# A change to a kernel

A Trainium2 kernel in Tile for eight cores. Each change is traced through the code before it is run; then its result is given, and at the end why.

## The inputs

From the reference program:

~~~python
kernel_name = 'mk_flamingo_gated_d1_seqx_r4_59b707'
~~~

The reference program's inputs, by name, type and shape, before any split over the cores:

~~~text
x: bfloat16 [4, 512, 256]
ctx_1024: bfloat16 [4, 512, 256]
g_xattn: bfloat16 [1]
g_ffn: bfloat16 [1]
L0_xattn_wq: bfloat16 [256, 256]
L0_xattn_bq: bfloat16 [256]
L0_xattn_wk: bfloat16 [256, 256]
L0_xattn_bk: bfloat16 [256]
L0_xattn_wv: bfloat16 [256, 256]
L0_xattn_bv: bfloat16 [256]
L0_ffn_Wq: bfloat16 [256, 256]
L0_ffn_Wk_c: bfloat16 [256, 64]
L0_ffn_Wv_c: bfloat16 [256, 64]
L0_ffn_Wk: bfloat16 [64, 256]
L0_ffn_Wv: bfloat16 [64, 256]
L0_ffn_Wo: bfloat16 [256, 256]
L0_ffn_W_shared_in: bfloat16 [256, 1024]
L0_ffn_W_shared_out: bfloat16 [512, 256]
L0_ffn_W1_shared: bfloat16 [256, 1024]
L0_ffn_W2_experts: bfloat16 [8, 512, 256]
L0_ffn_Wg_gate: bfloat16 [256, 2]
L0_ffn_We_gate: bfloat16 [256, 8]
L0_ffn_group_bias: bfloat16 [2]
L0_ffn_expert_bias: bfloat16 [8]
L0_ffn_norm1_w: bfloat16 [256]
L0_ffn_norm2_w: bfloat16 [256]
~~~

## The kernel

This version passes the check below.

~~~python
import numpy as np
import ml_dtypes
import concourse.bass as bass
import concourse.tile as tile
from concourse.masks import make_identity
from concourse import mybir
from concourse.libnrt import (
    PhysicalAddress,
    get_dma_mask_from_physical,
    logical_to_physical_core_id,
)
from concourse.kernels.custom_comms.operand import DstId, remote_transfer
F32 = mybir.dt.float32
F16 = mybir.dt.float16
BF = mybir.dt.bfloat16
AF = mybir.ActivationFunctionType
OP = mybir.AluOpType
AX = mybir.AxisListType
BATCH = ("core_a", "core_b")
def input_shard_spec():
    return {
        "x": (BATCH, "hbm", None),
        "ctx_1024": (BATCH, None, None),
    }
def _tables():
    ident = np.eye(128)
    mask = np.zeros((128, 4, 128), np.float32)
    for h in range(8):
        mask[h * 16:(h + 1) * 16, h % 4, :] = 1
    p = np.arange(128) % 16
    inv = 1.0 / 10000.0 ** (np.arange(0, 16, 2, dtype=np.float32) / 16)
    ang = np.arange(512, dtype=np.float32)[None, :] * inv[p // 2][:, None].astype(np.float32)
    rope = np.stack([np.cos(ang), np.sin(ang)], 1).reshape(128, 2, 2, 256)
    rope = np.ascontiguousarray(rope.transpose(2, 0, 1, 3)).astype(np.float32)
    return ident, mask, rope
def _engines(mask, n, skip=0):
    es = [e for e in range(16) if mask >> e & 1 and not skip >> e & 1][:n]
    assert len(es) == n
    return sum(1 << e for e in es)
SHIFT1 = 10.0
SHIFT2 = 40.0
SUM_MAX = 1e25
class Kern:
    def __init__(self, tc, ins, outs):
        self.tc, self.nc, self.ins, self.outs = tc, tc.nc, ins, outs
    def load(self):
        nc, ins, cp = self.nc, self.ins, self.cp
        _, mask, rope = _tables()
        t = lambda shape, dt, name: cp.tile(shape, dt, name=name)
        I = lambda k: ins["L0_xattn_" + k]
        Fn = lambda k: ins["L0_ffn_" + k]
        bc = lambda ap, n: ap[:].rearrange("(o n) -> o n", o=1).broadcast_to([128, n])
        rows = lambda ap: ap[:, :].rearrange("(c p) o -> p c o", p=128)
        self.x_bf = t([128, 2, 256], BF, "x_bf")
        nc.sync.dma_start(out=self.x_bf[:], in_=ins["x"][0].rearrange("(c p) d -> p c d", p=128))
        self.wnat = {k: t([128, 2, 256], BF, "n" + k) for k in ("wk", "wq", "wv")}
        nc.scalar.dma_start(out=self.wnat["wk"][:], in_=rows(I("wk")))
        nc.sync.dma_start(out=self.wnat["wq"][:], in_=rows(I("wq")))
        self.ctx = t([128, 4, 256], BF, "ctx")
        nc.sync.dma_start(out=self.ctx[:], in_=ins["ctx_1024"][0].rearrange("(c p) d -> p c d", p=128))
        self.bias = t([128, 3, 256], BF, "bias")
        nc.sync.dma_start(out=self.bias[:, 1, :], in_=bc(I("bk"), 256))
        nc.sync.dma_start(out=self.bias[:, 0, :], in_=bc(I("bq"), 256))
        self.mask = t([128, 4, 128], F16, "mask")
        nc.sync.dma_start(out=self.mask[:], in_=nc.inline_tensor(mask.astype(np.float16), name="hmask")[:])
        nc.sync.dma_start(out=self.wnat["wv"][:], in_=rows(I("wv")))
        nc.sync.dma_start(out=self.bias[:, 2, :], in_=bc(I("bv"), 256))
        self.warm = t([128, 1], F32, "warm")
        nc.vector.memset(self.warm[:], 0.0)
        nc.scalar.activation(self.warm[:], self.warm[:], AF.Exp)
        self.ident = t([128, 128], BF, "ident")
        make_identity(nc, self.ident[:])
        self.identh = t([128, 128], F16, "identh")
        nc.gpsimd.tensor_copy(self.identh[:], self.ident[:])
        self.eps = t([128, 1], F32, "eps")
        nc.vector.memset(self.eps[:], 1e-6)
        self.mhalf = t([128, 2], F32, "mhalf")
        nc.gpsimd.memset(self.mhalf[:], -0.5)
        self.avg = t([128, 1], BF, "avg")
        nc.vector.memset(self.avg[:], 1.0 / 128)
        self.idle = t([128, 512], BF, "idle")
        nc.vector.memset(self.idle[:], 0.0)
        self.keep_warm(6)
        self.one = t([128, 1], BF, "one")
        nc.vector.memset(self.one[:], 1.0)
        self.g = t([128, 2], BF, "g")
        self.tg = t([128, 2], F32, "tg")
    def load_late(self):
        nc, ins, cp = self.nc, self.ins, self.cp
        rope = _tables()[2]
        t = lambda shape, dt, name: cp.tile(shape, dt, name=name)
        Fn = lambda k: ins["L0_ffn_" + k]
        bc = lambda ap, n: ap[:].rearrange("(o n) -> o n", o=1).broadcast_to([128, n])
        rows = lambda ap: ap[:, :].rearrange("(c p) o -> p c o", p=128)
        self.Wc = t([128, 2, 128], BF, "Wc")
        nc.sync.dma_start(out=self.Wc[:, :, 0:64], in_=rows(Fn("Wk_c")))
        nc.sync.dma_start(out=self.Wc[:, :, 64:128], in_=rows(Fn("Wv_c")))
        self.Wkv = t([128, 256], BF, "Wkv")
        nc.sync.dma_start(out=self.Wkv[0:64, :], in_=Fn("Wk")[:, :])
        nc.sync.dma_start(out=self.Wkv[64:128, :], in_=Fn("Wv")[:, :])
        self.Wq = t([128, 2, 256], BF, "Wq")
        nc.sync.dma_start(out=self.Wq[:], in_=rows(Fn("Wq")))
        self.rope = t([128, 2, 256], F32, "rope")
        half = nc.sync.partition_id() % 2
        rt = nc.inline_tensor(rope, name="ropetab")
        nc.sync.dma_start(out=self.rope[:], in_=rt[bass.ds(half, 1)].rearrange("o p a t -> (o p) a t"))
        self.Wo = t([128, 2, 256], BF, "Wo")
        nc.sync.dma_start(out=self.Wo[:], in_=rows(Fn("Wo")))
        nc.gpsimd.dma_start(out=self.g[:, 0:1], in_=bc(ins["g_xattn"], 1))
        nc.gpsimd.dma_start(out=self.g[:, 1:2], in_=bc(ins["g_ffn"], 1))
        self.n1 = t([128, 256], BF, "n1")
        nc.gpsimd.dma_start(out=self.n1[:], in_=bc(Fn("norm1_w"), 256))
        self.n2 = t([128, 256], BF, "n2")
        nc.gpsimd.dma_start(out=self.n2[:], in_=bc(Fn("norm2_w"), 256))
        self.Wg = t([128, 2, 10], BF, "Wg")
        nc.gpsimd.dma_start(out=self.Wg[:, :, 0:2], in_=rows(Fn("Wg_gate")))
        nc.gpsimd.dma_start(out=self.Wg[:, :, 2:10], in_=rows(Fn("We_gate")))
        self.gb = t([128, 10], BF, "gb")
        nc.gpsimd.dma_start(out=self.gb[:, 0:2], in_=bc(Fn("group_bias"), 2))
        nc.gpsimd.dma_start(out=self.gb[:, 2:10], in_=bc(Fn("expert_bias"), 8))
        self.W1 = t([128, 2, 1024], BF, "W1")
        nc.sync.dma_start(out=self.W1[:], in_=rows(Fn("W1_shared")))
        self.Ws = t([128, 2, 1024], BF, "Ws")
        nc.sync.dma_start(out=self.Ws[:], in_=rows(Fn("W_shared_in")))
        self.Wso = t([128, 4, 256], BF, "Wso")
        nc.sync.dma_start(out=self.Wso[:], in_=rows(Fn("W_shared_out")))
        self.W2 = t([128, 8, 4, 256], BF, "W2")
        for j in range(4):
            nc.sync.dma_start(
                out=self.W2[:, 2 * j:2 * j + 2], in_=Fn("W2_experts")[2 * j:2 * j + 2].rearrange("e (c p) d -> p e c d", p=128))
    def evac(self, eng, dst, src, scale=1.0):
        nc = self.nc
        if eng == "act":
            nc.scalar.activation(dst, src, AF.Copy, scale=scale)
        elif scale == 1.0:
            nc.vector.tensor_copy(dst, src)
        else:
            nc.vector.tensor_scalar(dst, src, scale, None, op0=OP.mult)
    def wtile(self, shape, dt, name):
        return self.wp.tile(shape, dt, name=name, tag="w")
    def stile(self, shape, dt, name):
        return self.scp.tile(shape, dt, name=name, tag="s")
    def ftile(self, shape, dt, name):
        return self.fp.tile(shape, dt, name=name, tag="f")
    def otile(self, shape, dt, name):
        return self.op.tile(shape, dt, name=name, tag="o")
    def transpose2(self, dst, src, eng, ps=None):
        nc = self.nc
        if ps is None:
            ps = self.wtile([128, 2, 128], F16, "tps")
        for c in range(2):
            nc.tensor.transpose(ps[:, c, :], src[:, c * 128:(c + 1) * 128], self.identh[:])
        self.evac(eng, dst, ps[:])
    def qblocks(self, dst, qT, grp):
        src = qT.rearrange("p (o t) -> p o t", o=1).broadcast_to([128, 4, 128])
        self.nc.vector.tensor_tensor(dst[:, grp], src, self.mask[:], op=OP.mult)
    def keep_warm(self, n):
        ps = self.wtile([128, 512], F32, "warm_ps")
        for _ in range(n):
            self.nc.tensor.matmul(ps[:], lhsT=self.idle[:, 0:128], rhs=self.idle[:], start=True, stop=True)
    def S(self, i):
        nc = self.nc
        qblk, grp, kt, _, _, _, shift = self.steps[i]
        s = self.stile([128, 8, 128], F32, "s_ps")
        for a in range(2):
            r = slice(64 * a, 64 * a + 64)
            nc.tensor.matmul(s[:, 4 * a:4 * a + 4, :], lhsT=kt()[r], rhs=qblk()[r, grp, :, :], start=True, stop=True)
        p = self.pp.tile([128, 8, 128], BF, name="p_sb")
        self.exp = nc.scalar.activation(p[:], s[:], AF.Exp, bias=-shift).ins
        self.probs[i] = p
    def P(self, i):
        nc = self.nc
        _, grp, _, v, o_ps, first, _ = self.steps[i]
        p = self.probs.pop(i)
        for h in range(8):
            nc.tensor.matmul(o_ps()[:, grp * 8 + h, :], lhsT=p[:, h, :], rhs=v()[:, grp * 8 + h, :],
                             start=first and h == 0, stop=True, skip_group_check=True)
    def normalized(self, o, o_ps, grp, slot):
        nc = self.nc
        rc = self.rcs[:, slot, grp * 8:grp * 8 + 8].rearrange("p (h o) -> p h o", o=1)
        nc.vector.reciprocal(rc, o_ps[:, grp * 8:grp * 8 + 8, 16:17])
        nc.vector.tensor_tensor(o.rearrange("p (h e) -> p h e", h=8), o_ps[:, grp * 8:grp * 8 + 8, 0:16],
                                rc.broadcast_to([128, 8, 16]), op=OP.mult)
    def start(self):
        tc, nc = self.tc, self.nc
        t = lambda shape, dt, name: self.cp.tile(shape, dt, name=name)
        self.rcs = t([128, 4, 16], F32, "rcs")
        st = t([128, 2, 6], F32, "bst")
        mv = t([128, 2, 2], F32, "bmv")
        rs = t([128, 2], F32, "brs")
        for qt in range(2):
            nc.vector.bn_stats(st[:, qt, :], self.x_bf[:, qt, :])
        for qt in range(2):
            nc.vector.bn_aggr(mv[:, qt, :], st[:, qt, :])
        nc.vector.tensor_scalar(rs[:], mv[:, :, 1], 1e-5, None, op0=OP.add)
        self.pow0 = nc.gpsimd.tensor_tensor(rs[:], rs[:], self.mhalf[:], op=OP.pow).ins
        wT = {}
        wT["wk"] = self.wtrans("wk", self.wtile, "dve")
        wT["wq"] = self.wtrans("wq", self.wtile, "act")
        ctxT = [t([128, 2, 256], BF, "ctxT%d" % i) for i in range(2)]
        xn = [t([128, 256], F16, "xn%d" % i) for i in range(2)]
        xnT = [t([128, 2, 128], F16, "xnT%d" % i) for i in range(2)]
        def context(half):
            ps = self.stile([128, 2, 256], BF, "cps")
            for ic in range(2):
                for c in range(2):
                    nc.tensor.transpose(ps[:, ic, c * 128:(c + 1) * 128],
                                        self.ctx[:, 2 * half + c, ic * 128:(ic + 1) * 128], self.ident[:])
            self.evac("act", ctxT[half][:], ps[:])
        for qt in range(2):
            nc.vector.tensor_scalar(xn[qt][:], self.x_bf[:, qt, :], mv[:, qt, 0:1], rs[:, qt:qt + 1],
                                    op0=OP.subtract, op1=OP.mult)
        context(0)
        self.transpose2(xnT[0][:], xn[0][:], "dve", self.otile([128, 2, 128], F16, "xps"))
        bps = self.wtile([128, 4], F32, "bps")
        bcol = t([128, 4], F32, "bcol")
        for j in range(4):
            nc.tensor.matmul(bps[:, j:j + 1], lhsT=self.bias[:, j // 2, (j % 2) * 128:(j % 2 + 1) * 128], rhs=self.avg[:],
                             start=True, stop=True, skip_group_check=True)
        nc.vector.tensor_copy(bcol[:], bps[:])
        context(1)
        kT = [t([128, 512], F16, "kT%d" % g) for g in range(2)]
        qT = [[t([128, 128], F16, "qT%d%d" % (g, i)) for i in range(2)] for g in range(2)]
        self.qblk = [[t([128, 2, 4, 128], F16, "qblk%d%d" % (a, i)) for i in range(2)] for a in range(2)]
        self.kT1 = kT
        self.v1 = [t([128, 16, 17], BF, "v%d" % c) for c in range(4)]
        for c in range(4):
            nc.gpsimd.memset(self.v1[c][:, :, 16:17], 1.0)
        for qt in range(2):
            nc.gpsimd.memset(self.vv[qt][0][:, :, 16:17], 1.0)
        def queries(grp, qt):
            ps = self.wtile([128, 128], F32, "pq")
            for ic in range(2):
                nc.tensor.matmul(ps[:], lhsT=wT["wq"][:, ic, grp * 128:(grp + 1) * 128], rhs=xnT[qt][:, ic, :],
                                 start=(ic == 0), stop=(ic == 1))
            nc.vector.tensor_scalar(qT[grp][qt][:], ps[:], bcol[:, grp:grp + 1], 0.25, op0=OP.add, op1=OP.mult)
            self.qblocks(self.qblk[0][qt], qT[grp][qt][:], grp)
        def keys(grp, half, eng):
            ps = self.wtile([128, 256], F32, "pk")
            for ic in range(2):
                nc.tensor.matmul(ps[:], lhsT=wT["wk"][:, ic, grp * 128:(grp + 1) * 128], rhs=ctxT[half][:, ic, :],
                                 start=(ic == 0), stop=(ic == 1))
            dst, b = kT[grp][:, half * 256:(half + 1) * 256], bcol[:, 2 + grp:3 + grp]
            if eng == "act":
                nc.scalar.activation(dst, ps[:], AF.Identity, bias=b)
            else:
                nc.vector.tensor_scalar(dst, ps[:], b, None, op0=OP.add)
        def values(c):
            ps = self.wtile([128, 256], F32, "pv")
            for ic in range(2):
                nc.tensor.matmul(ps[:], lhsT=ctxT[c // 2][:, ic, (c % 2) * 128:(c % 2 + 1) * 128], rhs=wT["wv"][:, ic, :],
                                 start=(ic == 0), stop=(ic == 1))
            nc.vector.tensor_tensor(self.v1[c][:, :, 0:16], ps[:].rearrange("p (h e) -> p h e", h=16),
                                    self.bias[:, 2, :].rearrange("p (h e) -> p h e", h=16), op=OP.add)
        queries(0, 0)
        keys(0, 0, "act")
        keys(0, 1, "dve")
        self.S(0)
        self.S(1)
        queries(1, 0)
        self.S(2)
        keys(1, 0, "dve")
        keys(1, 1, "dve")
        wT["wv"] = self.wtrans("wv", self.otile, "dve")
        self.S(3)
        values(0)
        values(1)
        self.P(0)
        self.S(4)
        values(2)
        values(3)
        self.P(1)
        self.S(5)
        self.P(2)
        self.P(3)
        self.transpose2(xnT[1][:], xn[1][:], "dve")
        queries(0, 1)
        queries(1, 1)
    def wtrans(self, k, pool, eng):
        nc = self.nc
        ps = pool([128, 2, 256], BF, "wps")
        for oc in range(2):
            for ic in range(2):
                nc.tensor.transpose(ps[:, ic, oc * 128:(oc + 1) * 128],
                                    self.wnat[k][:, oc, ic * 128:(ic + 1) * 128], self.ident[:])
        w = self.cp.tile([128, 2, 256], BF, name="T" + k)
        self.evac(eng, w[:], ps[:])
        return w
    def compose(self):
        nc = self.nc
        with self.tc.issue_after(self.exp):
            nc.scalar.activation(self.tg[:], self.g[:], AF.Tanh)
        t = lambda shape, dt, name: self.cp.tile(shape, dt, name=name)
        pair = lambda ap: ap.rearrange("p (a two) -> p a two", two=2)
        ps = self.wtile([128, 2, 128], BF, "pwc")
        for ic in range(2):
            nc.tensor.transpose(ps[:, ic, :], self.Wc[:, ic, :], self.ident[:])
        WcT = t([128, 2, 128], BF, "WcT")
        nc.vector.tensor_copy(WcT[:], ps[:])
        yield
        self.Wkr = t([128, 2, 2, 256], F16, "Wkr")
        self.Wvf = t([128, 2, 256], F16, "Wvf")
        for ic in range(2):
            ps = self.wtile([128, 256], F32, "pwk")
            nc.tensor.matmul(ps[:], lhsT=WcT[0:64, ic, :], rhs=self.Wkv[0:64, :], start=True, stop=True)
            nc.vector.tensor_copy(self.Wkr[:, ic, 0, :], ps[:])
            d, s = pair(self.Wkr[:, ic, 1, :]), pair(self.Wkr[:, ic, 0, :])
            nc.gpsimd.tensor_scalar(d[:, :, 0], s[:, :, 1], -1.0, None, op0=OP.mult)
            nc.gpsimd.tensor_copy(d[:, :, 1], s[:, :, 0])
            ps = self.wtile([128, 256], F32, "pwv")
            nc.tensor.matmul(ps[:], lhsT=WcT[64:128, ic, :], rhs=self.Wkv[64:128, :], start=True, stop=True)
            nc.vector.tensor_copy(self.Wvf[:, ic, :], ps[:])
            yield
        self.Wqr = t([128, 2, 2, 256], BF, "Wqr")
        with self.tc.issue_after(self.pow0):
            for ic in range(2):
                nc.gpsimd.tensor_scalar(self.Wqr[:, ic, 0, :], self.Wq[:, ic, :], 0.25, None, op0=OP.mult)
                d, s = pair(self.Wqr[:, ic, 1, :]), pair(self.Wqr[:, ic, 0, :])
                nc.gpsimd.tensor_scalar(d[:, :, 0], s[:, :, 1], -1.0, None, op0=OP.mult)
                nc.gpsimd.tensor_copy(d[:, :, 1], s[:, :, 0])
            self.n2g = t([128, 256], F32, "n2g")
            nc.gpsimd.tensor_scalar(self.n2g[:], self.n2[:], self.tg[:, 1:2], None, op0=OP.mult)
    def middle(self, qt, exchange=True):
        nc, sp = self.nc, self.sp
        ev = "act" if qt else "dve"
        x1 = self.x1[qt]
        st = sp.tile([128, 2, 6], F32, name="cst")
        o = sp.tile([128, 256], F32, name="o_sb")
        for grp in range(2):
            gs = slice(grp * 128, (grp + 1) * 128)
            self.normalized(o[:, gs], self.o1[qt], grp, qt)
            nc.vector.scalar_tensor_tensor(x1[:, gs], o[:, gs], self.tg[:, 0:1], self.x_bf[:, qt, gs], op0=OP.mult, op1=OP.add)
            nc.vector.bn_stats(st[:, grp, :], x1[:, gs])
            if grp == 0:
                yield
        mv = sp.tile([128, 2], F32, name="cmv")
        nc.vector.bn_aggr(mv[:], st[:])
        rs = sp.tile([128, 1], F32, name="crs")
        nc.vector.tensor_scalar(rs[:], mv[:, 1:2], 1e-5, None, op0=OP.add)
        nc.gpsimd.tensor_tensor(rs[:], rs[:], self.mhalf[:, 0:1], op=OP.pow)
        srch = sp.tile([128, 256], F16, name="srch")
        nc.vector.tensor_scalar(srch[:], x1[:], mv[:, 0:1], rs[:], op0=OP.subtract, op1=OP.mult)
        yield
        srcT = sp.tile([128, 2, 128], F16, name="srcT")
        self.transpose2(srcT[:], srch[:], "dve")
        yield
        rt = self.rope[:, :, qt * 128:(qt + 1) * 128]
        kown, vown = self.kk[qt][0], self.vv[qt][0]
        for grp in range(2):
            self.rotated(kown[:, grp, :], self.Wkr, srcT, rt, grp)
        ps = self.wtile([128, 256], F32, "pv2")
        for ic in range(2):
            nc.tensor.matmul(ps[:], lhsT=srcT[:, ic, :], rhs=self.Wvf[:, ic, :], start=(ic == 0), stop=(ic == 1))
        self.evac(ev, vown[:, :, 0:16], ps[:].rearrange("p (h e) -> p h e", h=16))
        if exchange:
            self.send([qt], self.cc.sems[qt])
        yield
        q2T = sp.tile([128, 2, 128], F16, name="q2T")
        for grp in range(2):
            self.rotated(q2T[:, grp, :], self.Wqr, srcT, rt, grp)
            self.qblocks(self.qblk[1][qt], q2T[:, grp, :], grp)
        nc.gpsimd.tensor_scalar(self.src[qt][:], x1[:], mv[:, 0:1], rs[:], op0=OP.subtract, op1=OP.mult)
    def rotated(self, dst, w, srcT, rt, grp):
        nc = self.nc
        ps = self.wtile([128, 2, 128], F32, "prot")
        for a in range(2):
            for ic in range(2):
                nc.tensor.matmul(ps[:, a, :], lhsT=w[:, ic, a, grp * 128:(grp + 1) * 128], rhs=srcT[:, ic, :],
                                 start=(ic == 0), stop=(ic == 1), skip_group_check=True)
        m = self.sp.tile([128, 2, 128], F16, name="rot")
        nc.vector.tensor_tensor(m[:], ps[:], rt, op=OP.mult)
        nc.vector.tensor_tensor(dst, m[:, 0, :], m[:, 1, :], op=OP.add)
    def arms(self):
        for arm in self.tc.SwitchCoreId([mybir.EngineType.Pool], n=256):
            par = arm.node_id_4 & 1
            phys = [logical_to_physical_core_id(arm.logical - arm.logical % 8 + r, par, trn_type="TRN2") for r in range(8)]
            yield arm, phys, arm.logical % 8
    def send(self, qts, sem):
        cc = self.cc
        for arm, phys, me in self.arms():
            pa = PhysicalAddress.from_phys(phys[me ^ 1])
            mask = get_dma_mask_from_physical(phys[me], phys[me ^ 1])
            to = [DstId(rid=arm.pa.rid, pnc=pa.pnc)]
            m1 = _engines(mask, 8)
            m2 = _engines(mask, 8, m1)
            for qt in qts:
                (kown, koth), (vown, voth) = self.kk[qt], self.vv[qt]
                cc.remote_dma_fused([
                    remote_transfer(dst_ids=to, dma_engine_mask=m1, remote_sem=sem.sem, src=kown[:], dst=koth[:]),
                    remote_transfer(dst_ids=to, dma_engine_mask=m2, remote_sem=sem.sem, src=vown[:], dst=voth[:]),
                ])
        cc.wait_inc(sem, 16 * len(qts), acquire=[a for qt in qts for a in (self.kk[qt][1][:], self.vv[qt][1][:])])
    def rms_scale(self, u, name, eng):
        nc, sp = self.nc, self.sp
        junk = sp.tile([128, 256], BF, name="junk")
        ss = sp.tile([128, 1], F32, name="ss" + name)
        if eng == "act":
            nc.scalar.activation(junk[:], u, AF.Square, scale=1.0 / 16, accum_out=ss[:])
        else:
            nc.vector.scalar_tensor_tensor(junk[:], u, 1.0 / 256, u, op0=OP.mult, op1=OP.mult, accum_out=ss[:])
        rs = sp.tile([128, 1], F32, name="rr" + name)
        nc.vector.tensor_scalar(rs[:], ss[:], 1e-6, None, op0=OP.add)
        nc.gpsimd.tensor_tensor(rs[:], rs[:], self.mhalf[:, 0:1], op=OP.pow)
        return rs
    def hidden(self, w, fT, name, qt):
        nc = self.nc
        tile = self.wtile if self.fp is None else self.ftile
        ps = [tile([128, 4, 128], F32, name + "ab"[a]) for a in range(2)]
        for a in range(2):
            for c in range(4):
                for ic in range(2):
                    nc.tensor.matmul(ps[a][:, c, :], lhsT=w[:, ic, a * 512 + c * 128:a * 512 + (c + 1) * 128],
                                     rhs=fT[:, ic, :], start=(ic == 0), stop=(ic == 1), skip_group_check=True)
        return ps
    def swiglu(self, ps, name, pool):
        nc, sp = self.nc, self.sp
        th = sp.tile([128, 4, 128], F32, name="th")
        self.tanh = nc.scalar.activation(th[:], ps[0][:, :, :], AF.Tanh, scale=0.5).ins
        h = sp.tile([128, 4, 128], BF, name="hT" + name)
        u = sp.tile([128, 4, 128], F32, name="su")
        nc.vector.scalar_tensor_tensor(u[:], th[:], 1.0, ps[0][:, :, :], op0=OP.add, op1=OP.mult)
        if pool:
            bb = sp.tile([128, 4, 128], F32, name="bb")
            nc.scalar.activation(bb[:], ps[1][:, :, :], AF.Copy, scale=0.5)
            nc.gpsimd.tensor_tensor(h[:], u[:], bb[:], op=OP.mult)
        else:
            nc.vector.scalar_tensor_tensor(h[:], u[:], 0.5, ps[1][:, :, :], op0=OP.mult, op1=OP.mult)
        return h
    def gates(self, fT, tile):
        nc, sp = self.nc, self.sp
        ps = tile([128, 10], F32, "pg")
        for ic in range(2):
            nc.tensor.matmul(ps[:], lhsT=fT[:, ic, :], rhs=self.Wg[:, ic, :], start=(ic == 0), stop=(ic == 1))
        lg = sp.tile([128, 10], F32, name="lg")
        nc.vector.tensor_tensor(lg[:], ps[:], self.gb[:], op=OP.add)
        yield
        ng = sp.tile([128, 1], F32, name="ng")
        nc.vector.tensor_reduce(ng[:], lg[:, 0:2], axis=AX.X, op=OP.max, negate=True)
        pen = sp.tile([128, 2], F32, name="pen")
        nc.vector.tensor_scalar(pen[:, 0:1], lg[:, 0:1], lg[:, 1:2], -1e30, op0=OP.is_lt, op1=OP.mult)
        nc.vector.tensor_scalar(pen[:, 1:2], lg[:, 0:1], lg[:, 1:2], -1e30, op0=OP.is_ge, op1=OP.mult)
        eg = sp.tile([128, 2], F32, name="eg")
        sg = sp.tile([128, 1], F32, name="sg")
        nc.scalar.activation(eg[:], lg[:, 0:2], AF.Exp, bias=ng[:], accum_out=sg[:])
        le = sp.tile([128, 2, 4], F32, name="le")
        nc.vector.tensor_tensor(le[:], lg[:, 2:10].rearrange("p (a b) -> p a b", a=2),
                                pen[:].rearrange("p (a o) -> p a o", o=1).broadcast_to([128, 2, 4]), op=OP.add)
        lef = le[:].rearrange("p a b -> p (a b)")
        yield
        m8 = sp.tile([128, 8], F32, name="m8")
        nc.vector.max(m8[:], lef)
        yield
        ne = sp.tile([128, 1], F32, name="ne")
        nc.vector.tensor_scalar(ne[:], m8[:, 0:1], -1.0, None, op0=OP.mult)
        nc.vector.memset(m8[:, 2:8], 3e38)
        ee = sp.tile([128, 8], F32, name="ee")
        se = sp.tile([128, 1], F32, name="se")
        nc.scalar.activation(ee[:], lef, AF.Exp, bias=ne[:], accum_out=se[:])
        rep = sp.tile([128, 8], F32, name="rep")
        nc.vector.match_replace(out=rep[:], in_to_replace=m8[:], in_values=lef, imm_value=3.3e38)
        yield
        den = sp.tile([128, 1], F32, name="den")
        nc.vector.tensor_tensor(den[:], sg[:], se[:], op=OP.mult)
        nc.vector.reciprocal(den[:], den[:])
        keep = sp.tile([128, 8], F32, name="keep")
        nc.vector.scalar_tensor_tensor(keep[:], rep[:], 3.2e38, ee[:], op0=OP.is_ge, op1=OP.mult)
        yield
        w = sp.tile([128, 8], F32, name="wexp")
        nc.vector.tensor_scalar(w[:], keep[:], den[:], None, op0=OP.mult)
        self.wexp = w
    def ffn(self, qt):
        nc, sp = self.nc, self.sp
        ev = "act" if qt else "dve"
        tile = self.wtile
        sa = sp.tile([128, 256], F16, name="sa")
        for grp in range(2):
            self.normalized(sa[:, grp * 128:(grp + 1) * 128], self.o2[qt], grp, 2 + qt)
            yield
        saT = sp.tile([128, 2, 128], F16, name="saT")
        self.transpose2(saT[:], sa[:], ev, tile([128, 2, 128], F16, "tps"))
        yield
        ps = tile([128, 256], F32, "po")
        for ic in range(2):
            nc.tensor.matmul(ps[:], lhsT=saT[:, ic, :], rhs=self.Wo[:, ic, :], start=(ic == 0), stop=(ic == 1))
        u = sp.tile([128, 256], F32, name="u1")
        nc.vector.tensor_tensor(u[:], ps[:], self.src[qt][:], op=OP.add)
        yield
        rs = self.rms_scale(u[:], "a", ev)
        f = sp.tile([128, 256], F16, name="f16")
        nc.vector.scalar_tensor_tensor(f[:], u[:], rs[:], self.n1[:], op0=OP.mult, op1=OP.mult)
        fT = sp.tile([128, 2, 128], F16, name="fT")
        self.transpose2(fT[:], f[:], ev, tile([128, 2, 128], F16, "tps"))
        yield
        for _ in self.gates(fT, tile):
            pass
        w = self.wexp
        h = self.swiglu(self.hidden(self.W1, fT, "h1", qt), "r", False)
        yield
        sh = self.swiglu(self.hidden(self.Ws, fT, "h2", qt), "s", True)
        if qt == 1:
            dm = sp.tile([128, 1], F32, name="dm")
            with self.tc.issue_after(self.tanh):
                nc.scalar.activation(dm[:], self.eps[:], AF.Sqrt)
        yield
        ps = (self.otile if qt else self.wtile)([128, 256], F32, "psh")
        nc.tensor.matmul(ps[:], lhsT=self.identh[:], rhs=f[:], start=True, stop=False)
        acc = sp.tile([128, 256], F32, name="acc")
        first = True
        for b in range(4):
            ep = self.ftile([128, 2, 256], F32, "pe")[:, :, :]
            for c in range(4):
                nc.tensor.matmul(ep, lhsT=h[:, c, :], rhs=self.W2[:, 2 * b:2 * b + 2, c, :], start=(c == 0), stop=(c == 3))
            ys = []
            for j in range(2):
                e = 2 * b + j
                if b % 2 == 0:
                    y = sp.tile([128, 256], F16, name="ye%d" % j)
                    nc.scalar.activation(y[:], ep[:, j, :], AF.Copy, scale=w[:, e:e + 1])
                    ys.append(y)
                elif first:
                    first = False
                    nc.vector.tensor_scalar(acc[:], ep[:, j, :], w[:, e:e + 1], None, op0=OP.mult)
                else:
                    nc.vector.scalar_tensor_tensor(acc[:], ep[:, j, :], w[:, e:e + 1], acc[:], op0=OP.mult, op1=OP.add)
            if b % 2 == 0:
                held = ys
            else:
                for y in held:
                    nc.tensor.matmul(ps[:], lhsT=self.identh[:], rhs=y[:], start=False, stop=False)
            yield
        for c in range(4):
            nc.tensor.matmul(ps[:], lhsT=sh[:, c, :], rhs=self.Wso[:, c, :], start=False, stop=(c == 3))
        nc.vector.tensor_tensor(acc[:], ps[:], acc[:], op=OP.add)
        if qt == 0:
            rs = self.rms_scale(acc[:], "b", "dve")
        else:
            ss = sp.tile([128, 1], F32, name="ssb1")
            junk = sp.tile([128, 256], BF, name="junk")
            nc.scalar.activation(junk[:], acc[:], AF.Square, scale=1.0 / 16, accum_out=ss[:])
            sq = sp.tile([128, 1], F32, name="sqb")
            nc.scalar.activation(sq[:], ss[:], AF.Sqrt, bias=self.eps[:])
            rs = sp.tile([128, 1], F32, name="rsb")
            nc.vector.reciprocal(rs[:], sq[:])
        z = sp.tile([128, 256], F32, name="z")
        nc.vector.tensor_tensor(z[:], acc[:], self.n2g[:], op=OP.mult)
        yield
        nc.vector.scalar_tensor_tensor(self.yout[qt][:], z[:], rs[:], self.x1[qt][:], op0=OP.mult, op1=OP.add)
    def gather(self, sems, every, eng):
        tc, nc, cc = self.tc, self.nc, self.cc
        for arm, phys, me in self.arms():
            pa = PhysicalAddress.from_phys(phys[0])
            mask = _engines(get_dma_mask_from_physical(phys[me], phys[0]), 8)
            for qt in range(2):
                cc.remote_dma(every[qt][:, me], self.yout[qt][:], remote_sem=sems[qt], pid=pa.pnc,
                              routing_id=arm.pa.rid, dma_engine_mask=mask)
            if me == 0:
                for qt in range(2):
                    cc.wait_inc(sems[qt], 64, acquire=[every[qt][:]])
        out = self.outs[0][:, :, :].rearrange("a b d -> (a b d)").rearrange("(r c p d) -> c p r d", r=8, c=2, p=128)
        with tc.If(nc.partition_id() == 0):
            for qt in range(2):
                eng.dma_start(out=out[qt], in_=every[qt][:])
    def check_sums(self):
        nc, cc = self.nc, self.cc
        t = lambda shape, dt, name: self.cp.tile(shape, dt, name=name)
        rcs = self.rcs[:].rearrange("p a b -> p (a b)")
        ok = t([128, 64], F32, "ok")
        nc.vector.tensor_scalar(ok[:], rcs, 1.0 / SUM_MAX, None, op0=OP.is_ge)
        both = t([128, 64], F32, "okboth")
        cnt = t([128, 1], F32, "okcnt")
        nc.vector.scalar_tensor_tensor(both[:], rcs, SUM_MAX, ok[:], op0=OP.is_le, op1=OP.mult, accum_out=cnt[:])
        cntb = t([128, 1], BF, "okcntb")
        nc.vector.tensor_copy(cntb[:], cnt[:])
        ps = self.wtile([1, 1], F32, "okps")
        nc.tensor.matmul(ps[:], lhsT=cntb[:], rhs=self.one[:], start=True, stop=True)
        mine = t([1, 16], F32, "okmine")
        nc.vector.tensor_copy(mine[:], ps[:].broadcast_to([1, 16]))
        cc.remote_dma_broadcast_einops(self.okall[:], mine[:], remote_sem=cc.sems[4], repeat="R p f -> S p R f")
    def redo_if_unsafe(self):
        nc, tc, cc = self.nc, self.tc, self.cc
        t = lambda shape, dt, name: self.cp.tile(shape, dt, name=name)
        cc.wait_inc(cc.sems[4], 16, acquire=[self.okall[:]])
        tot = t([1, 1], F32, "oktot")
        nc.vector.tensor_reduce(tot[:], self.okall[:, :, 0], axis=AX.X, op=OP.add)
        bad = t([1, 1], mybir.dt.int32, "bad")
        nc.vector.tensor_scalar(bad[:], tot[:], 8 * 128 * 64 - 0.5, None, op0=OP.is_lt)
        rv = nc.values_load(bad[0:1, 0:1], min_val=0, max_val=1)
        with tc.If(rv > 0):
            self.redo()
    def attend_exact(self, qblk, kts, vts):
        nc, sp = self.nc, self.sp
        o_ps = self.otile([128, 16, 17], F32, "o_ps")
        for h in range(16):
            s = self.ftile([128, 512], F32, "sx")
            for j, kt in enumerate(kts):
                r = slice(h % 8 // 4 * 64, h % 8 // 4 * 64 + 64)
                nc.tensor.matmul(s[:, j * 128:(j + 1) * 128], lhsT=qblk[r, h // 8, h % 4, :],
                                 rhs=kt[h // 8][r], start=(j == 0), stop=(j == 3), skip_group_check=True)
            mx = sp.tile([128, 1], F32, name="mx")
            nc.vector.tensor_reduce(mx[:], s[:], axis=AX.X, op=OP.max, negate=True)
            p = sp.tile([128, 512], BF, name="px")
            nc.scalar.activation(p[:], s[:], AF.Exp, bias=mx[:])
            pt = self.wtile([128, 4, 128], BF, "ptx")
            for j in range(4):
                nc.tensor.transpose(pt[:, j, :], p[:, j * 128:(j + 1) * 128], self.ident[:])
            ptb = sp.tile([128, 4, 128], BF, name="ptx_sb")
            nc.vector.tensor_copy(ptb[:], pt[:])
            for j in range(4):
                nc.tensor.matmul(o_ps[:, h, :], lhsT=ptb[:, j, :], rhs=vts[j][:, h, :],
                                 start=(j == 0), stop=(j == 3), skip_group_check=True)
        return o_ps
    def redo(self):
        cc = self.cc
        chunk = lambda g, c: self.kT1[g][:, c * 128:(c + 1) * 128]
        for qt in range(2):
            self.o1[qt] = self.attend_exact(self.qblk[0][qt], [[chunk(g, c) for g in range(2)] for c in range(4)], self.v1)
            for _ in self.middle(qt, False):
                pass
        self.send([0, 1], cc.sems[5])
        kts = [[self.kk[q][o][:, g, :] for g in range(2)] for o in range(2) for q in range(2)]
        vts = [self.vv[q][o] for o in range(2) for q in range(2)]
        for qt in range(2):
            self.o2[qt] = self.attend_exact(self.qblk[1][qt], kts, vts)
            for _ in self.ffn(qt):
                pass
        self.gather([cc.sems[6], cc.sems[7]], self.every[2:4], self.nc.gpsimd)
    def run(self):
        nc = self.nc
        t = lambda shape, dt, name: self.cp.tile(shape, dt, name=name)
        self.x1 = [t([128, 256], F32, "x1_%d" % i) for i in range(2)]
        self.src = [t([128, 256], F32, "src%d" % i) for i in range(2)]
        self.o1, self.o2, self.probs, self.steps = {}, {}, {}, []
        def acc(store, qt):
            def get():
                if qt not in store:
                    store[qt] = self.otile([128, 16, 17], F32, "o_ps")
                return store[qt]
            return get
        for qt in range(2):
            for grp in range(2):
                for c in range(4):
                    self.steps.append((lambda qt=qt: self.qblk[0][qt], grp,
                                       lambda grp=grp, c=c: self.kT1[grp][:, c * 128:(c + 1) * 128],
                                       lambda c=c: self.v1[c], acc(self.o1, qt), grp == 0 and c == 0, SHIFT1))
        for qt in range(2):
            for kq in range(2):
                for oth in range(2):
                    for grp in range(2):
                        self.steps.append((lambda qt=qt: self.qblk[1][qt], grp,
                                           lambda kq=kq, oth=oth, grp=grp: self.kk[kq][oth][:, grp, :],
                                           lambda kq=kq, oth=oth: self.vv[kq][oth], acc(self.o2, qt),
                                           (kq, oth, grp) == (0, 0, 0), SHIFT2))
        self.spool = self.tc.psum_pool(name="sps", bufs=2)
        self.scp = self.spool.__enter__()
        E = mybir.EngineType
        S, P = self.S, self.P
        with self.tc.manual_schedule(engines={E.Activation, E.DVE, E.PE, E.Pool, E.SP}):
            self.load()
            self.start()
            self.load_late()
        with self.tc.manual_schedule(engines={E.PE}):
            m = [self.middle(0), self.middle(1)]
            comp = self.compose()
            f = [self.ffn(0), self.ffn(1)]
            def go(g, n=1):
                for _ in range(n):
                    next(g, None)
            at = {6: [comp], 7: [comp], 8: [comp], 9: [comp], 11: [m[0]], 12: [m[0]], 13: [m[0]]}
            for i in range(6, 18):
                S(i)
                if i not in (9, 17):
                    P(i - 2)
                if i in (8, 16):
                    P(i - 1)
                    go(m[i // 16])
                if i in at:
                    go(at[i][0])
                if i in (6, 14):
                    go(m[i // 14])
            S(18)
            P(16)
            S(19)
            P(17)
            P(18)
            self.keep_warm(2)
            go(m[1])
            P(19)
            go(m[1], 2)
            for i in range(20, 32):
                S(i)
                if i >= 22 and i != 25:
                    P(i - 2)
                if i == 24:
                    go(f[0])
                    P(23)
                    go(f[0])
                if i in (25, 26, 29, 30, 31):
                    go(f[0])
            P(30)
            go(f[1])
            P(31)
            go(f[1])
            self.spool.__exit__(None, None, None)
            with self.tc.psum_pool(name="fps", bufs=4) as self.fp:
                for k, n in [(0, 1), (1, 1), (0, 1), (1, 1), (0, 2), (1, 3), (0, 9), (1, 20)]:
                    go(f[k], n)
                    if k == 1 and n == 3:
                        self.check_sums()
                self.gather(self.cc.sems[2:4], self.every[0:2], nc.sync)
        with self.tc.psum_pool(name="xps", bufs=4) as self.fp:
            self.redo_if_unsafe()
def kernel(tc, ins, outs):
    nc = tc.nc
    k = Kern(tc, ins, outs)
    with (
        tc.sbuf_pool(name="const", bufs=1) as k.cp,
        tc.sbuf_pool(name="work", bufs=2) as k.sp,
        tc.sbuf_pool(name="probs", bufs=4) as k.pp,
        tc.psum_pool(name="wps", bufs=3) as k.wp,
        tc.psum_pool(name="ops", bufs=1) as k.op,
    ):
        k.fp = None
        t = lambda shape, dt, name: k.cp.tile(shape, dt, name=name)
        k.kk = [[t([128, 2, 128], F16, "k%d%d" % (i, a)) for a in range(2)] for i in range(2)]
        k.vv = [[t([128, 16, 17], BF, "vv%d%d" % (i, a)) for a in range(2)] for i in range(2)]
        k.every = [t([128, 8, 256], BF, "every%d" % i) for i in range(4)]
        k.yout = [t([128, 256], BF, "yout%d" % i) for i in range(2)]
        k.okall = t([1, 8, 16], F32, "okall")
        shared = [k.okall[:], *[a[:] for a in k.every], *[k.kk[i][1][:] for i in range(2)], *[k.vv[i][1][:] for i in range(2)]]
        with tc.collective(replica_groups=[list(range(8))], shared_outs=shared, sems=8) as k.cc:
            k.run()
~~~

## The check

Each version is built for the chip and then run in the instruction-level simulator with its race detector on. The run must end, and the outputs must be finite and agree with the reference within bounds. A version can fail by a data race, a semaphore race, a deadlock, NaN or inf, wrong values, a read of memory that it has not written, or a refusal by the build. The simulator fills memory that was never written with NaN and refuses most reads of bytes that still belong to an earlier tile. Tile gives a tile its slot at its first write; tiles of one tag take their slots in the order in which the code first writes them, while other ready work may be reordered; a deadlock over slots is found when the kernel is built.

## Change 1, to the kernel above

~~~diff
--- before.py
+++ after.py
@@ -173,13 +173,13 @@
         _, grp, _, v, o_ps, first, _ = self.steps[i]
         p = self.probs.pop(i)
         for h in range(8):
-            nc.tensor.matmul(o_ps()[:, grp * 8 + h, :], lhsT=p[:, h, :], rhs=v()[:, grp * 8 + h, :],
+            nc.tensor.matmul(o_ps()[:, h, :], lhsT=p[:, h, :], rhs=v()[:, grp * 8 + h, :],
                              start=first and h == 0, stop=True, skip_group_check=True)
     def normalized(self, o, o_ps, grp, slot):
         nc = self.nc
         rc = self.rcs[:, slot, grp * 8:grp * 8 + 8].rearrange("p (h o) -> p h o", o=1)
-        nc.vector.reciprocal(rc, o_ps[:, grp * 8:grp * 8 + 8, 16:17])
-        nc.vector.tensor_tensor(o.rearrange("p (h e) -> p h e", h=8), o_ps[:, grp * 8:grp * 8 + 8, 0:16],
+        nc.vector.reciprocal(rc, o_ps[:, :, 16:17])
+        nc.vector.tensor_tensor(o.rearrange("p (h e) -> p h e", h=8), o_ps[:, :, 0:16],
                                 rc.broadcast_to([128, 8, 16]), op=OP.mult)
     def start(self):
         tc, nc = self.tc, self.nc
@@ -258,21 +258,19 @@
         self.S(0)
         self.S(1)
         queries(1, 0)
-        self.S(2)
+        wT["wv"] = self.wtrans("wv", self.otile, "dve")
         keys(1, 0, "dve")
         keys(1, 1, "dve")
-        wT["wv"] = self.wtrans("wv", self.otile, "dve")
-        self.S(3)
+        self.S(2)
         values(0)
         values(1)
         self.P(0)
-        self.S(4)
+        self.S(3)
         values(2)
         values(3)
         self.P(1)
-        self.S(5)
+        self.S(4)
         self.P(2)
-        self.P(3)
         self.transpose2(xnT[1][:], xn[1][:], "dve")
         queries(0, 1)
         queries(1, 1)
@@ -328,7 +326,7 @@
         o = sp.tile([128, 256], F32, name="o_sb")
         for grp in range(2):
             gs = slice(grp * 128, (grp + 1) * 128)
-            self.normalized(o[:, gs], self.o1[qt], grp, qt)
+            self.normalized(o[:, gs], self.o1[qt, grp], grp, qt)
             nc.vector.scalar_tensor_tensor(x1[:, gs], o[:, gs], self.tg[:, 0:1], self.x_bf[:, qt, gs], op0=OP.mult, op1=OP.add)
             nc.vector.bn_stats(st[:, grp, :], x1[:, gs])
             if grp == 0:
@@ -474,7 +472,7 @@
         tile = self.wtile
         sa = sp.tile([128, 256], F16, name="sa")
         for grp in range(2):
-            self.normalized(sa[:, grp * 128:(grp + 1) * 128], self.o2[qt], grp, 2 + qt)
+            self.normalized(sa[:, grp * 128:(grp + 1) * 128], self.o2[qt, grp], grp, 2 + qt)
             yield
         saT = sp.tile([128, 2, 128], F16, name="saT")
         self.transpose2(saT[:], sa[:], ev, tile([128, 2, 128], F16, "tps"))
@@ -589,7 +587,7 @@
             self.redo()
     def attend_exact(self, qblk, kts, vts):
         nc, sp = self.nc, self.sp
-        o_ps = self.otile([128, 16, 17], F32, "o_ps")
+        o_ps = [self.otile([128, 8, 17], F32, "o_ps") for _ in range(2)]
         for h in range(16):
             s = self.ftile([128, 512], F32, "sx")
             for j, kt in enumerate(kts):
@@ -606,21 +604,21 @@
             ptb = sp.tile([128, 4, 128], BF, name="ptx_sb")
             nc.vector.tensor_copy(ptb[:], pt[:])
             for j in range(4):
-                nc.tensor.matmul(o_ps[:, h, :], lhsT=ptb[:, j, :], rhs=vts[j][:, h, :],
+                nc.tensor.matmul(o_ps[h // 8][:, h % 8, :], lhsT=ptb[:, j, :], rhs=vts[j][:, h, :],
                                  start=(j == 0), stop=(j == 3), skip_group_check=True)
         return o_ps
     def redo(self):
         cc = self.cc
         chunk = lambda g, c: self.kT1[g][:, c * 128:(c + 1) * 128]
         for qt in range(2):
-            self.o1[qt] = self.attend_exact(self.qblk[0][qt], [[chunk(g, c) for g in range(2)] for c in range(4)], self.v1)
+            self.o1[qt, 0], self.o1[qt, 1] = self.attend_exact(self.qblk[0][qt], [[chunk(g, c) for g in range(2)] for c in range(4)], self.v1)
             for _ in self.middle(qt, False):
                 pass
         self.send([0, 1], cc.sems[5])
         kts = [[self.kk[q][o][:, g, :] for g in range(2)] for o in range(2) for q in range(2)]
         vts = [self.vv[q][o] for o in range(2) for q in range(2)]
         for qt in range(2):
-            self.o2[qt] = self.attend_exact(self.qblk[1][qt], kts, vts)
+            self.o2[qt, 0], self.o2[qt, 1] = self.attend_exact(self.qblk[1][qt], kts, vts)
             for _ in self.ffn(qt):
                 pass
         self.gather([cc.sems[6], cc.sems[7]], self.every[2:4], self.nc.gpsimd)
@@ -630,26 +628,26 @@
         self.x1 = [t([128, 256], F32, "x1_%d" % i) for i in range(2)]
         self.src = [t([128, 256], F32, "src%d" % i) for i in range(2)]
         self.o1, self.o2, self.probs, self.steps = {}, {}, {}, []
-        def acc(store, qt):
+        def acc(store, *key):
             def get():
-                if qt not in store:
-                    store[qt] = self.otile([128, 16, 17], F32, "o_ps")
-                return store[qt]
+                if key not in store:
+                    store[key] = self.otile([128, 8, 17], F32, "o_ps")
+                return store[key]
             return get
         for qt in range(2):
             for grp in range(2):
                 for c in range(4):
                     self.steps.append((lambda qt=qt: self.qblk[0][qt], grp,
                                        lambda grp=grp, c=c: self.kT1[grp][:, c * 128:(c + 1) * 128],
-                                       lambda c=c: self.v1[c], acc(self.o1, qt), grp == 0 and c == 0, SHIFT1))
+                                       lambda c=c: self.v1[c], acc(self.o1, qt, grp), c == 0, SHIFT1))
+        order = [[(kq, oth, grp) for kq in range(2) for oth in range(2) for grp in range(2)],
+                 [(kq, oth, grp) for grp in range(2) for kq in range(2) for oth in range(2)]]
         for qt in range(2):
-            for kq in range(2):
-                for oth in range(2):
-                    for grp in range(2):
-                        self.steps.append((lambda qt=qt: self.qblk[1][qt], grp,
-                                           lambda kq=kq, oth=oth, grp=grp: self.kk[kq][oth][:, grp, :],
-                                           lambda kq=kq, oth=oth: self.vv[kq][oth], acc(self.o2, qt),
-                                           (kq, oth, grp) == (0, 0, 0), SHIFT2))
+            for kq, oth, grp in order[qt]:
+                self.steps.append((lambda qt=qt: self.qblk[1][qt], grp,
+                                   lambda kq=kq, oth=oth, grp=grp: self.kk[kq][oth][:, grp, :],
+                                   lambda kq=kq, oth=oth: self.vv[kq][oth], acc(self.o2, qt, grp),
+                                   (kq, oth) == (0, 0), SHIFT2))
         self.spool = self.tc.psum_pool(name="sps", bufs=2)
         self.scp = self.spool.__enter__()
         E = mybir.EngineType
@@ -665,47 +663,31 @@
             def go(g, n=1):
                 for _ in range(n):
                     next(g, None)
-            at = {6: [comp], 7: [comp], 8: [comp], 9: [comp], 11: [m[0]], 12: [m[0]], 13: [m[0]]}
-            for i in range(6, 18):
+            extras = {
+                5: [(m[0], 1), (comp, 1)], 6: [(comp, 1)], 7: [(comp, 1)], 8: [(comp, 1)],
+                9: [(m[0], 1)], 12: [(m[0], 1)], 13: [(m[0], 1), (m[1], 1)], 14: [(m[0], 1)],
+                17: [(m[1], 1)], 19: [(None, 2), (m[1], 3)],
+                24: [(f[0], 1)], 25: [(f[0], 1)], 26: [(f[0], 1)], 27: [(f[0], 1)], 29: [(f[0], 1), (f[1], 1)],
+                30: [(f[0], 1)], 31: [(f[0], 1)],
+            }
+            for i in range(5, 32):
                 S(i)
-                if i not in (9, 17):
+                if i != 20:
                     P(i - 2)
-                if i in (8, 16):
-                    P(i - 1)
-                    go(m[i // 16])
-                if i in at:
-                    go(at[i][0])
-                if i in (6, 14):
-                    go(m[i // 14])
-            S(18)
-            P(16)
-            S(19)
-            P(17)
-            P(18)
-            self.keep_warm(2)
-            go(m[1])
-            P(19)
-            go(m[1], 2)
-            for i in range(20, 32):
-                S(i)
-                if i >= 22 and i != 25:
-                    P(i - 2)
-                if i == 24:
-                    go(f[0])
-                    P(23)
-                    go(f[0])
-                if i in (25, 26, 29, 30, 31):
-                    go(f[0])
+                if i == 19:
+                    P(18)
+                for g, n in extras.get(i, []):
+                    if g is None:
+                        self.keep_warm(n)
+                    else:
+                        go(g, n)
             P(30)
-            go(f[1])
             P(31)
-            go(f[1])
             self.spool.__exit__(None, None, None)
             with self.tc.psum_pool(name="fps", bufs=4) as self.fp:
-                for k, n in [(0, 1), (1, 1), (0, 1), (1, 1), (0, 2), (1, 3), (0, 9), (1, 20)]:
+                for k, n in [(1, 1), (0, 1), (1, 1), (0, 1), (1, 1), (0, 2), (1, 2), (0, 1), (1, 1), (0, 1), (1, 20)]:
                     go(f[k], n)
-                    if k == 1 and n == 3:
-                        self.check_sums()
+                self.check_sums()
                 self.gather(self.cc.sems[2:4], self.every[0:2], nc.sync)
         with self.tc.psum_pool(name="xps", bufs=4) as self.fp:
             self.redo_if_unsafe()
@@ -716,8 +698,8 @@
         tc.sbuf_pool(name="const", bufs=1) as k.cp,
         tc.sbuf_pool(name="work", bufs=2) as k.sp,
         tc.sbuf_pool(name="probs", bufs=4) as k.pp,
-        tc.psum_pool(name="wps", bufs=3) as k.wp,
-        tc.psum_pool(name="ops", bufs=1) as k.op,
+        tc.psum_pool(name="wps", bufs=2) as k.wp,
+        tc.psum_pool(name="ops", bufs=2) as k.op,
     ):
         k.fp = None
         t = lambda shape, dt, name: k.cp.tile(shape, dt, name=name)
~~~

### Trace

1. The diff, hunk by hunk.
 - `P`: writes `o_ps()[:, h, :]`, without the group offset.
 - `normalized`: reads all 8 heads of a per-group tile.
 - `start`: `wv` transposes move before `S(2)`. S(5) and P(3) leave `start`.
 - `middle`, `ffn`: read `self.o1[qt, grp]` and `self.o2[qt, grp]`.
 - `attend_exact`, `redo`: two `[128, 8, 17]` tiles, with keys `(qt, 0)` and `(qt, 1)`.
 - `run`: `acc(store, *key)`, a `first` flag per group, and a group-major step order for `o2` of qt 1.
 - Schedule: the `at` table and special cases become `extras`, with a loop over i = 5..31.
 - Tail: a new list of `(k, n)`, with `check_sums` after it.
 - Pools: `wps` goes 3→2 and `ops` 1→2.

2. PSUM space. The `s` tile `[128, 8, 128]` F32 is 4096 bytes, so 2 banks; with bufs=2 it takes 4. `wps` takes 2 and `ops` 2, for a total of 8. An `o_ps` tile is 8·17·4 = 544 bytes, one bank. After `spool` exits, `fps` takes 4 one-bank tiles (`[128, 4, 128]` F32 is 2048 bytes). The total is 8 of 8 banks, which fits.

3. Accumulation flags. Each group now has its own tile, and so its own bank. `start=first and h == 0` clears that bank's bits once. The Trainium skill's PSUM page says `first_mm` clears the whole 2 KiB bank on the written quadrants and that later matmuls overwrite where the bit is clear. Heads 1..7 of the first step therefore overwrite, and later steps add. `first` is `c == 0` for o1 and `(kq, oth) == (0, 0)` for o2: steps 0, 4, 8, 12, 16, 17, 24, 28, exactly one per tile. The sums are sound.

4. Do P and S still cover every step once? `start` issues S(0)..S(4) and P(0)..P(2). The loop issues S(5) and P(3) at i=5, and P(17) and P(18) at i=19. It skips P at 20, issues P(19) at 21 and P(29) at 31, then P(30) and P(31). Each P occurs once. At most four `probs` tiles are live: at i=19 before its P's, p17, p18 and p19 are live; at i=20, p19 and p20. Covered.

5. Slots of tag "o", two of them. The order is xps, wv's wps, o1(0,0), o1(0,1), o1(1,0), o1(1,1), o2(0,0), o2(0,1), o2(1,0), o2(1,1), psh. o1(1,0) is first written by P(8) at i=10, and o1(0,0) is read at i=5. o1(1,1) is first written by P(12) at i=14, and o1(0,1) is read at i=9. o2(0,0) comes at i=18, with o1(1,0) read at 13. o2(0,1) comes at i=19, with o1(1,1) read at 17. o2(1,0) comes at i=26, with o2(0,0) read at 24. o2(1,1) comes at i=30, with o2(0,1) read at 25. No cycle appears.

6. Does each `normalized` come after the last P of its tile? m[0] at i=5 follows P(3), and at 9 follows P(7). m[1] at 13 follows P(11), and at 17 follows P(15). f[0] at 24 follows P(22), the last step of group 0 (16, 18, 20, 22), and at 25 follows P(23). f[1] at 29 follows P(27); its next step is after P(31). All are complete.

7. The other operands read in m[0]'s first trip. `extras[5]` is `[(m[0], 1), (comp, 1)]`, and the loop `for g, n in extras.get(i, [])` calls `go(m[0], 1)` first. `middle(0)` runs to its first `yield`. It calls `normalized`, then `nc.vector.scalar_tensor_tensor(x1[:, gs], o[:, gs], self.tg[:, 0:1], self.x_bf[:, qt, gs], op0=OP.mult, op1=OP.add)`. Who has written `self.tg` by then?

8. `load` only creates it: `self.tg = t([128, 2], F32, "tg")`. `load_late` loads `self.g` through two DMAs, not `tg`. The one writer in the printed code is in `compose`: `nc.scalar.activation(self.tg[:], self.g[:], AF.Tanh)`. `compose()` is a generator, so `comp = self.compose()` runs none of its body; that body starts at the first `next`. In `extras[5]` this first `next` is the second entry, after m[0]'s trip.

9. Was the order different before? At i=6 the earlier loop ran `if i in at: go(at[i][0])`, with `at[6]` = `[comp]`, and only then `if i in (6, 14): go(m[i // 14])`, which is m[0]. So tanh was traced first and the read depended on it. Now the read is traced first.

10. Could Tile reorder the read behind the tanh? Tile derives dependencies from access history in trace order. At the read, `tg` has no earlier writer, so no read-after-write edge exists. The later tanh can only get a write-after-read edge, which holds it behind the DVE read. `manual_schedule(engines={E.PE})` does not alter the traced data dependencies. The read is therefore of 4 bytes per partition that nobody has written on any schedule. `tg` in `const` also has no slot before its first write. The finding is a read of an unwritten tile, reached by every core.

11. Remaining places. compose finishes at i=8, and `Wkr`/`Wvf` are first used by m[0] at i=13. m[0] ends at 14, writing `qblk[1][0]` before S(16). The send at 13 precedes S(18), which reads `kk[0][1]`. m[1] takes three trips at 19, writing own keys before S(20) and `qblk[1][1]` before S(24).

12. `wps` with two slots. `hidden` for f[0] at 30 and 31 runs while `self.fp is None`, and it holds two "w" tiles, which fit. In the tail f[0]'s `psh` holds one slot while f[1]'s `tps` and `po` pass through the other, and f[1]'s `hidden` uses `ftile`. `check_sums` runs after the final `(1, 20)`, so both psh tiles are finished. No deadlock is seen.

13. Weighing. Banks, flags, slots and probabilities hold. The deciding fault is the swapped order in `extras[5]`: `tg` is read at its first use before its only writer. It is certain on every schedule. If the read were let through, NaN fill would flow into x1, but the unwritten read itself comes first. The forecast is a failure as a read of memory never written; a refusal by the builder over the same read is the smaller possibility.

Verdict before the run: it reads memory that it has not written, or goes out of bounds (chance of passing: 3 in 100).

### Result

The version read memory that it had not written, or went out of bounds.

~~~text
concourse.bass_interp.WorkerFailure: Worker process crashed during simulation: 1 (exit code 1), 2 (exit code 1), 3 (exit code 1), 4 (exit code 1), 5 (exit code 1), 6 (exit code 1), 7 (exit code 1), 8 (exit code 1)
Worker 1 raised RuntimeError: Attempt to read data for sbuf tensor tg_180 (id: 41) accessed memory that's uninitialized
(The other workers' errors are in this exception's `raised`, and on stderr.)
~~~

## Trying a fix

Steps 7 to 10 of the trace found this fault. The message's sbuf tensor `tg_180` is the tile `tg`: `extras[5]` advances `m[0]` before `comp`, whose first trip holds the only write, the Tanh. The repair must trace that write first, as the earlier schedule did.

~~~diff
--- before.py
+++ after.py
@@ -665,5 +665,5 @@
                     next(g, None)
             extras = {
-                5: [(m[0], 1), (comp, 1)], 6: [(comp, 1)], 7: [(comp, 1)], 8: [(comp, 1)],
+                5: [(comp, 1), (m[0], 1)], 6: [(comp, 1)], 7: [(comp, 1)], 8: [(comp, 1)],
                 9: [(m[0], 1)], 12: [(m[0], 1)], 13: [(m[0], 1), (m[1], 1)], 14: [(m[0], 1)],
                 17: [(m[1], 1)], 19: [(None, 2), (m[1], 3)],
~~~

With `comp` first, the Tanh into `tg` precedes the read in `middle(0)`, so Tile adds the dependency. The Tanh waits for the exp of S(5), which needs nothing from `m[0]`, so no cycle arises. All four `comp` trips still end at i=8, before `Wkr` is used at 13 and `Wqr` at 14. Slots and bank totals do not change. The remaining risk is a fault in the two-slot `wps` schedule that this one hid. Chance of passing: 90 in 100.

The patched version passed the check.

The pass confirms that tracing `comp` first gives the read of `tg` its write; the feared fault in the two-slot `wps` did not show. The patched version was not run on a chip. The patch cures the fault by a true data dependency, adds no other order and gives up no part of the change. No other entry of `extras` pairs `comp` with a reader, and `comp` ends at i=8, before any trip reads the other tiles it writes, so the printed code shows no second place to mend.

## Why change 1 failed

The deciding rule is the check's refusal of reads of unwritten memory, together with Tile's edges, which come from the access history in trace order. Before the change, the loop at i = 6 ran `go(at[i][0])` ahead of `go(m[i // 14])`, and that order alone protected these lines.

A chip would be harmed too: by the code, the attention term added into group 0 of `x1[0]` would be scaled by whatever those SBUF bytes held (not run).

The trace in hindsight. Steps 7 to 10 decided it: the pair order in `extras[5]`, the single writer inside a generator, the earlier order at i = 6, and the missing edge. The recounts agree: 4 + 2 + 2 = 8 banks, start flags at steps 0, 4, 8, 12, 16, 17, 24 and 28, and four `compose` trips at i = 5 to 8.

The failure came in simulation, which settles step 13's doubt about a refusal by the builder.

To carry over. When a schedule table that drives generators is rewritten, check, within each entry and across entries, that the trip that first writes a tile's bytes is traced before any trip that reads them. The generator call itself runs none of the body, and a read traced before its writer gets no dependency on it.
